# A change to a kernel

A Trainium2 kernel in raw Bass. Each change is traced through the code before it is run; then its result is given, and at the end why.

## The inputs

The reference program's inputs, by name, type and shape:

~~~text
x: float32 [8, 128, 128]
ctx_1024: float32 [8, 120, 128]
L0_attn_Wqkv: float32 [384, 128]
L0_attn_Wg: float32 [16, 128]
L0_attn_bg: float32 [16]
L0_attn_Wb: float32 [16, 128]
L0_attn_bb: float32 [16]
L0_attn_Wout: float32 [128, 128]
L0_xattn_Wq: float32 [128, 128]
L0_xattn_bq: float32 [128]
L0_xattn_Wk: float32 [128, 128]
L0_xattn_bk: float32 [128]
L0_xattn_Wv: float32 [128, 128]
L0_xattn_bv: float32 [128]
L0_xattn_Wo: float32 [128, 128]
L0_xattn_bo: float32 [128]
L0_ffn_W1: float32 [128, 512]
L0_ffn_b1: float32 [512]
L0_ffn_quantum_phases: float32 [512]
L0_ffn_quantum_weights_real: float32 [512]
L0_ffn_quantum_weights_imag: float32 [512]
L0_ffn_W2: float32 [512, 128]
L0_ffn_b2: float32 [128]
L1_attn_W_in: float32 [128, 512]
L1_attn_b_in: float32 [512]
L1_attn_W_x: float32 [256, 32]
L1_attn_b_x: float32 [32]
L1_attn_W_dt: float32 [256, 256]
L1_attn_b_dt: float32 [256]
L1_attn_W_out: float32 [256, 128]
L1_attn_b_out: float32 [128]
L1_attn_A_log: float32 [256, 16]
L1_attn_D_param: float32 [256]
L1_xattn_gamma_media: float32 [128]
L1_xattn_beta_media: float32 [128]
L1_xattn_gamma_lat: float32 [128]
L1_xattn_beta_lat: float32 [128]
L1_xattn_Wq: float32 [128, 1024]
L1_xattn_bq: float32 [1024]
L1_xattn_Wkv: float32 [128, 2048]
L1_xattn_bkv: float32 [2048]
L1_xattn_Wo: float32 [1024, 128]
L1_xattn_bo: float32 [128]
L1_ffn_W_r: float32 [128, 128]
L1_ffn_W_k: float32 [128, 128]
L1_ffn_W_v: float32 [128, 128]
L1_ffn_mu_r: float32 [128]
L1_ffn_mu_k: float32 [128]
~~~

## The kernel

This version passes the check below. Parts that the changes do not touch are left out, as marked.

~~~python
from contextlib import ExitStack
import numpy as np
import concourse.bass as bass
from concourse import mybir
F32 = mybir.dt.float32
BF16 = mybir.dt.bfloat16
ALU = mybir.AluOpType
ACT = mybir.ActivationFunctionType
AX = mybir.AxisListType
P = 128
B, T, D = 8, 128, 128
BT = B * T
HB = B // 2
BANK = 512
H, DH = 16, 8
C = 8
NC = T // C
# ... lines 18 to 25 left out
XH = 8
KV = TC + T
EPS = 1e-5
TWO_PI = float(2 * np.pi)
# ... lines 30 to 55 left out
def decoder(nc, first, x, early, context, fold, late, rows, out):
    with ExitStack() as ctx:
        sems = {}
        def S(name):
            name = RIDES[name][0] if name in RIDES else name
            if name not in sems:
                sems[name] = ctx.enter_context(nc.semaphore(name))
            return sems[name]
        def after(name, n):
            return S(name), RIDES[name][1] + n
# ... lines 66 to 73 left out
        def W(name):
            pack, at, w = where[name]
            return tiles[pack][:, at:at + w]
        row_in = sb("rows_in", [P, len(ROWS), D])
        pick = sb("pick_wide", [3 * 2 * NS, 2 * NS, P], BF16)
        ident = W("ident")
# ... lines 80 to 87 left out
        fold_qk = sb("fold_qk", [P, XH, D])
        fold_vo = sb("fold_vo", [P, XH, D])
        fold_bq = sb("fold_bq", [P, XH])
        fold_bo = sb("fold_bo", [P, D])
# ... lines 92 to 103 left out
        ps = ctx.enter_context(nc.psum_tensor("ps", [P, 8 * BANK], F32))
# ... lines 105 to 117 left out
        def bank(k, n=1):
            return ps[:, k * BANK:(k + n) * BANK]
# ... lines 120 to 122 left out
        qkvt = A(B * (3 * D + 2 * H)).rearrange("p (n b h) -> p n b h", b=B, h=H)
# ... lines 124 to 126 left out
        sub_t = A(NC * 2 * DH * C)
        solved = A.at
        A.at = 0
        u_terms = A(2 * C * DH * (DH + 1)).rearrange("p (n t i j) -> p n t i j", n=2, t=C, i=DH)
# ... lines 131 to 137 stand in the diff
        norm2 = A(2 * T)
        inv = A(2 * T)
        K = A(T * DH).rearrange("p (t j) -> p t j", j=DH)
        Q = A(T * DH).rearrange("p (t j) -> p t j", j=DH)
        gates = A(2 * T)
        decay = A(T * C).rearrange("p (c t i) -> p c t i", t=C, i=C)
        bdecay = A(T * C).rearrange("p (c t i) -> p c t i", t=C, i=C)
        gcum = A(T).rearrange("p (c t) -> p c t", t=C)
        bgcum = A(T).rearrange("p (c t) -> p c t", t=C)
        low = A(T * C).rearrange("p (c t i) -> p c t i", t=C, i=C)
        att = A(T * C).rearrange("p (c t i) -> p c t i", t=C, i=C)
        X = A(T * 2 * DH).rearrange("p (c t n) -> p c t n", t=C, n=2 * DH)
        U = A(T * DH).rearrange("p (c t i) -> p c t i", t=C, i=DH)
        state = A(NC * DH * DH).rearrange("p (c i j) -> p c i j", i=DH, j=DH)
        Qg = A(T * DH).rearrange("p (c t j) -> p c t j", t=C, j=DH)
        NR = NC // 2
        gram = A.at
        prod_o = A(2 * NR * DH * C * DH)
        gram_k = arena[:, gram:gram + NC * DH * C * (C - 1) // 2]
        gram_q = arena[:, gram + NC * DH * C * (C - 1) // 2:gram + NC * DH * C * C]
        osb, ot = K.rearrange("p t j -> p (t j)"), Q.rearrange("p t j -> p (t j)")
# ... lines 159 to 168 stand in the diff
        s2_q = A(BT)
        s2_max, s2_den, s2_rden = A(B * H), A(B * H), A(B * H)
        s2_e, s2_p = A(B * NK), A(B * NK)
        s2_pT, s2_oT = A(BT), A(BT)
# ... lines 173 to 176 left out
        s3_th, s3_n, s3_sin, s3_cf, s3_bias = (sb(f"s3_{name}", [P, n * NF])[:] for name, n in
                                               (("th", 2), ("n", 2), ("sin", 2), ("cf", 1), ("bias", 1)))
# ... lines 179 to 199 left out
        s5_q = A(XH * BT).rearrange("p (h t) -> p h t", h=XH)
# ... lines 201 to 211 left out
        def within_chunk(tt, c):
            return tt(prod_a[:, :, c % NR].rearrange("p j t i -> p t i j"), att[:, c].unsqueeze(2).to_broadcast([P, C, DH, C]),
                      U[:, c].rearrange("p j i -> p i j").unsqueeze(1).to_broadcast([P, C, DH, C]), ALU.mult)
        def substitute(tt, then, room, first_chunk, end, i):
            n, left, cs = end - first_chunk, C - 1 - i, slice(first_chunk, end)
            terms = room[:, 0:n * left * 2 * DH].rearrange("p (c t n) -> p c t n", c=n, t=left)
# ... lines 218 to 223 stand in the diff
            soon = 3 * D + 2 * H + 2 + BT // 2
            sp.dma_start(tiles["first"][:, 0:soon], first[:, 0:soon]).then_inc(S("first_in"), 16)
            sp.dma_start(tiles["first"][:, soon:], first[:, soon:]).then_inc(S("second_in"), 16)
            sp.dma_start(xres[:], x).then_inc(S("x_in"), 16)
# ... lines 228 to 237 left out
        def _(ve):
            count = [0]
            def step(ins):
                count[0] += 1
                ins.then_inc(S("vector_step"), 1)
            def join():
                ve.wait_ge(S("vector_step"), count[0])
            def then(ins):
                step(ins)
                join()
            tt, stt, ts = nc.vector.tensor_tensor, nc.vector.scalar_tensor_tensor, nc.vector.tensor_scalar
            def add_residual(n, g, acc):
                h = slice(g * HB, (g + 1) * HB)
# ... lines 251 to 256 left out
            def norms(halves):
                last = None
                for n, g, src, dst, make in halves:
# ... lines 260 to 266 left out
                    last = (n, g, batches, src, dst)
# ... lines 268 to 271 left out
            def statistics(batches, src):
                for b in batches:
                    step(nc.vector.bn_stats(stats[:, b], src[:, b]))
                join()
                for b in batches:
                    step(nc.vector.bn_aggr(mv[:, b], stats[:, b]))
                join()
            def norm_finish(n, part, batches, src, dst):
                ve.wait_ge(S("rstd"), halves(n, part))
                for b in batches:
                    ts(dst[:, b], src[:, b], mv[:, b, 0:1], rstd[:, b:b + 1],
                       ALU.subtract, ALU.mult).then_inc(S("normed"), 1)
                ve.wait_ge(S("normed"), normed(n, batches[-1] + 1))
            for b in range(1, B, 2):
                ve.wait_ge(S("qkv_mm"), b + 1)
                nc.vector.tensor_copy(qkvt[:, :, b], bank(b)[:, 0:3 * D + 2 * H].rearrange("p (n h) -> p n h", h=H)).then_inc(S("qkv_odd"), 1)
            for n in range(2):
                h = slice(n * T, (n + 1) * T)
                ve.wait_ge(S("square"), n + 1)
                nc.vector.tensor_reduce(norm2[:, h], square[:, n * T * DH:(n + 1) * T * DH].rearrange("p (t j) -> p t j", j=DH),
                                        AX.X, ALU.add).then_inc(S("square_sum"), 1)
                ve.wait_ge(S("square_sum"), n + 1)
                ts(norm2[:, h], norm2[:, h], 1e-24, None, ALU.max).then_inc(S("floored"), 1)
            for n, dst in ((0, K), (1, Q)):
                h = slice(n * T, (n + 1) * T)
                ve.wait_ge(S("norm_root"), n + 1)
                then(nc.vector.reciprocal(inv[:, h], norm2[:, h]))
                tt(dst, bank(2 * n, 2).rearrange("p (j t) -> p t j", j=DH),
# ... lines 300 to 308 stand in the diff
            at, rows_k = 0, []
            for t in range(1, C):
                n = NC * t * DH
                rows_k.append(gram_k[:, at:at + n].rearrange("p (c i j) -> p c i j", i=t, j=DH))
                at += n
                step(tt(rows_k[-1], Kc[:, :, t:t + 1, :].to_broadcast([P, NC, t, DH]), Kp[:, :, 0:t, :], ALU.mult))
            join()
            ve.wait_ge(S("cleared"), 4)
            for t in range(1, C):
                step(nc.vector.tensor_reduce(low[:, :, t, 0:t], rows_k[t - 1], AX.X, ALU.add))
            ve.wait_ge(S("decayed"), 4)
# ... lines 320 to 329 stand in the diff
            ve.wait_ge(S("solved"), 1)
            ve.wait_ge(S("state_zero"), 1)
            ve.wait_ge(*after("kend_ps", 1))
            need = [0, 0]
            def half_step(g, ins):
                step(ins)
                need[g] = count[0]
            def half_join(g):
                ve.wait_ge(S("vector_step"), need[g])
            rows_i = [slice(0, DH // 2), slice(DH // 2, DH)]
# ... lines 340 to 351 stand in the diff
                                        state[:, c, h].unsqueeze(1).to_broadcast([P, C, HI, DH]), ALU.mult))
                    ve.wait_ge(S("u0_laid"), c)
                    for g, h in enumerate(rows_i):
                        half_join(g)
                        nc.vector.tensor_reduce(U[:, c, :, h], ut[:, :, h], AX.X, ALU.add).then_inc(S("u_ready"), 1)
                if c + 1 < NC:
# ... lines 358 to 364 stand in the diff
                                        ALU.mult))
                    ve.wait_ge(S("s_laid"), c + 1)
                    for g, h in enumerate(rows_i):
                        half_join(g)
                        nc.vector.tensor_reduce(state[:, c + 1, h], st[:, h], AX.X, ALU.add).then_inc(S("state_ready"), 1)
# ... lines 370 to 374 left out
            step(within_chunk(tt, c))
            ve.wait_ge(S("prods"), 2 * c + 1)
            step(nc.vector.tensor_reduce(parts[:, 0], prod_s[:, :, c % NR].rearrange("p j t i -> p t i j"), AX.X, ALU.add))
            join()
            then(nc.vector.tensor_reduce(parts[:, 1], prod_a[:, :, c % NR].rearrange("p j t i -> p t i j"), AX.X, ALU.add))
            tt(osb.rearrange("p (i t) -> p t i", i=DH)[:, c * C:], parts[:, 0], parts[:, 1], ALU.add).then_inc(S("osb_last"), 1)
            for n in range(2):
                ve.wait_ge(S("key0_mm"), n + 1)
                stt(key0[:, n * HB:(n + 1) * HB],
                    bank(n)[:, 0:HB * TC].rearrange("p (b t) -> p b t", b=HB)[:, :, 0:NK], W("bk0"),
                    W("mask_k").unsqueeze(1).to_broadcast([P, HB, NK]), ALU.add, ALU.mult).then_inc(S("key0"), 1)
# ... lines 386 to 388 left out
            for n in range(2):
                ve.wait_ge(S("val0_mm"), n + 1)
                tt(val0[0:NK, n * HB:(n + 1) * HB], bank(2 + n)[0:NK].rearrange("p (b c) -> p b c", b=HB),
                   W("mask_v")[0:NK].unsqueeze(1).to_broadcast([NK, HB, D]), ALU.mult).then_inc(S("val0"), 1)
# ... lines 393 to 397 left out
            for b in range(B):
                step(nc.vector.bn_stats(cstats[0:TC, b], cr[0:TC, b]))
            join()
            for b in range(B):
                step(nc.vector.bn_aggr(cmv[0:TC, b], cstats[0:TC, b]))
            join()
            ts(cveps[0:TC], cmv[0:TC, :, 1], EPS, None, ALU.add).then_inc(S("ctx_var"), 1)
            def by_head(ap, g):
                return ap[:, g * HB:(g + 1) * HB].unsqueeze(2).to_broadcast([P, HB, NM, H])
            s2m, s2d, s2r = (ap.rearrange("p (b h) -> p b h", h=H) for ap in (s2_max, s2_den, s2_rden))
            s2e, s2p = (ap.rearrange("p (b m h) -> p b m h", b=B, h=H) for ap in (s2_e, s2_p))
            for g in range(2):
                h = slice(g * HB, (g + 1) * HB)
                ve.wait_ge(S("score0"), (g + 1) * HB)
                sc = bank(2 + g).rearrange("p (b n) -> p b n", b=HB)[:, :, 0:NK]
                then(nc.vector.tensor_reduce(s2m[:, h], sc.rearrange("p b (m h) -> p b h m", h=H), AX.X, ALU.max))
                tt(s2e[:, h], sc.rearrange("p b (m h) -> p b m h", h=H), by_head(s2m, g),
                   ALU.subtract).then_inc(S("score0_shift"), 1)
            for g in range(2):
                h = slice(g * HB, (g + 1) * HB)
                ve.wait_ge(S("exp0"), g + 1)
                then(nc.vector.tensor_reduce(s2d[:, h], s2e[:, h].rearrange("p b m h -> p b h m"), AX.X, ALU.add))
# ... lines 420 to 422 left out
            for b in range(B):
                ts(kv_ctx[0:TC, b], cr[0:TC, b], cmv[0:TC, b, 0:1], crstd[0:TC, b:b + 1],
                   ALU.subtract, ALU.mult).then_inc(S("ctx_norm"), 1)
            norms(stage_norms(2, 2))
            def fraction(k):
# ... lines 428 to 432 left out
                stt(turns, whole, ROUND, turns, ALU.subtract, ALU.subtract).then_inc(S("fraction"), 1)
# ... lines 434 to 534 left out
            for k in range(2 * B):
# ... lines 536 to 538 left out
                tt(pr, pr, s5_rden[:, k % 2].unsqueeze(2).to_broadcast([P, 4, KV]), ALU.mult).then_inc(S("prob5"), 1)
# ... lines 540 to 561 left out
            for part, (first, last) in enumerate(PARTS):
# ... lines 563 to 569 left out
        def _(po):
            count = [0]
            def step(ins):
                count[0] += 1
                ins.then_inc(S("pool_step"), 1)
            def join():
                po.wait_ge(S("pool_step"), count[0])
            def then(ins):
                step(ins)
                join()
            tt, ts = nc.gpsimd.tensor_tensor, nc.gpsimd.tensor_scalar
            nc.gpsimd.memset(low, 0.0).then_inc(S("cleared"), 1)
# ... lines 582 to 585 left out
            step(nc.gpsimd.memset(decay.rearrange("p c t i -> p c (t i)")[:, :, 0::C + 1], 1.0))
# ... lines 587 to 589 left out
            po.wait_ge(S("gates"), 2)
            for t in range(1, C):
                ins = tt(decay[:, :, t, 0:t], decay[:, :, t - 1, 0:t],
                         alpha[:, :, t:t + 1].to_broadcast([P, NC, t]), ALU.mult)
# ... lines 594 to 597 left out
            tt(gcum, decay[:, :, :, 0], alpha[:, :, 0:1].to_broadcast([P, NC, C]), ALU.mult).then_inc(S("decayed"), 1)
            po.wait_ge(S("decayed"), 2)
            then(tt(bgcum, gcum, beta, ALU.mult))
            ts(bgcum, bgcum, -1.0, None, ALU.mult).then_inc(S("decayed"), 1)
            tt(bdecay, decay, beta.unsqueeze(3).to_broadcast([P, NC, C, C]), ALU.mult).then_inc(S("decayed"), 1)
            po.wait_ge(S("decayed"), 4)
            po.wait_ge(S("unit"), 1)
            tt(X[:, :, :, DH:], K.rearrange("p (c t) j -> p c t j", t=C),
               bgcum.unsqueeze(3).to_broadcast([P, NC, C, DH]), ALU.mult).then_inc(S("w_start"), 1)
            po.wait_ge(S("unit"), 2)
            Kc = K.rearrange("p (c t) j -> p c t j", t=C)
            Qc = Q.rearrange("p (c t) j -> p c t j", t=C)
            at = 0
            for t in range(C):
                n = NC * (t + 1) * DH
                tt(gram_q[:, at:at + n].rearrange("p (c i j) -> p c i j", i=t + 1, j=DH),
                   Qc[:, :, t:t + 1, :].to_broadcast([P, NC, t + 1, DH]), Kc[:, :, 0:t + 1, :],
                   ALU.mult).then_inc(S("gram_q"), 1)
                at += n
# ... lines 617 to 631 stand in the diff
            join()
            po.wait_ge(S("unit"), 2)
            po.wait_ge(S("solved"), 1)
            for c in range(NC):
# ... lines 636 to 639 left out
                tt(prod_s[:, :, c % NR].rearrange("p j t i -> p t i j"), Qg[:, c].unsqueeze(2).to_broadcast([P, C, DH, DH]),
                   state[:, c].unsqueeze(1).to_broadcast([P, C, DH, DH]), ALU.mult).then_inc(S("prods"), 1)
                if c < NC - 1:
                    if c:
                        po.wait_ge(S("u_ready"), 2 * c)
                    else:
                        po.wait_ge(*after("u_first", 1))
                    within_chunk(tt, c).then_inc(S("prods"), 1)
            def power(n, g):
                h = slice(g * HB, (g + 1) * HB)
                po.wait_ge(S("var"), halves(n, g))
                tt(rstd[:, h], veps[:, h], mhalf[:, h], ALU.pow).then_inc(S("rstd"), 1)
            def residual(n, g, bias):
                h = slice(g * HB, (g + 1) * HB)
                po.wait_ge(S("normed"), normed(n - 1, (g + 1) * HB))
                tt(xres[:, h], xrow[:, (n - 1) % 2, h], bias.unsqueeze(1).to_broadcast([P, HB, D]),
                   ALU.add).then_inc(S("residual"), 1)
            po.wait_ge(S("late_in"), 16)
            step(ts(s3_th[:, 0:NF], W("theta"), 1.0, None, ALU.mult))
            step(ts(s3_th[:, NF:], W("theta"), TWO_PI / 4, None, ALU.add))
            join()
            then(ts(s3_n, s3_th, 1 / TWO_PI, ROUND, ALU.mult, ALU.add))
            then(ts(s3_n, s3_n, ROUND, None, ALU.subtract))
            then(ts(s3_sin, s3_n, 6.28125, None, ALU.mult))
            then(tt(s3_th, s3_th, s3_sin, ALU.subtract))
            then(ts(s3_sin, s3_n, TWO_PI - 6.28125, None, ALU.mult))
            then(tt(s3_th, s3_th, s3_sin, ALU.subtract))
# ... lines 667 to 672 left out
            po.wait_ge(S("fold_bo_sum"), 1)
            tt(fold_bo[:], fold_bo[:], row_in[:, ROWS.index("bo1")], ALU.add).then_inc(S("fold_bo"), 1)
# ... lines 675 to 681 left out
            step(tt(s3_n[:, 0:NF], s3_sin[:, NF:], W("w_re"), ALU.mult))
            step(tt(s3_n[:, NF:], s3_sin[:, 0:NF], W("w_im"), ALU.mult))
# ... lines 684 to 695 left out
            for n in range(NH):
                ts(diag_d[:, n], ident, W("d_skip")[:, n:n + 1], None, ALU.mult).then_inc(S("diag_d"), 1)
            po.wait_ge(S("normed"), normed(3))
            nc.gpsimd.memset(fade.rearrange("p n (b t) -> p (n b) t", t=T)[:, :, 0:1], 0.0).then_inc(S("fade_zero"), 1)
            def between(k):
                if k == 1:
                    po.wait_ge(S("dt_exp"), 2)
                    step(ts(dtu[:, 1], dt_e[:, 1], 1.0, 1.0, ALU.mult, ALU.add))
                if k == 2:
                    join()
                    step(ts(dtu[:, 1], dtu[:, 1], 1.0, -1.0, ALU.mult, ALU.add))
                if k == 4:
                    join()
                    step(tt(dtu[:, 1], dt_e[:, 1], dtu[:, 1], ALU.subtract))
                if k == 5:
                    join()
                    po.wait_ge(S("dt_relu"), 2)
                    step(tt(dt[:, 1], dt[:, 1], dtu[:, 1], ALU.add))
# ... lines 714 to 720 left out
                if k == 10:
                    po.wait_ge(S("ctx_norm"), B)
                    po.wait_ge(S("rows_in"), 16)
                    step(tt(kv_ctx[0:TC], kv_ctx[0:TC],
                            row_in[0:TC, ROWS.index("g_med")].unsqueeze(1).to_broadcast([TC, B, D]), ALU.mult))
                if k == 12:
                    join()
                    tt(kv_ctx[0:TC], kv_ctx[0:TC], row_in[0:TC, ROWS.index("be_med")].unsqueeze(1).to_broadcast([TC, B, D]),
# ... lines 729 to 736 left out
            for g in range(2):
                power(4, g)
                h = slice(g * HB, (g + 1) * HB)
# ... lines 740 to 744 left out
            for g in range(2):
                residual(5, g, fold_bo[:])
            po.wait_ge(S("turned"), 4 * B)
            po.wait_ge(S("normed"), normed(7))
            then(tt(kv_lat[:], kv_lat[:], row_in[:, ROWS.index("g_lat")].unsqueeze(1).to_broadcast([P, B, D]), ALU.mult))
            tt(kv_lat[:], kv_lat[:], row_in[:, ROWS.index("be_lat")].unsqueeze(1).to_broadcast([P, B, D]),
# ... lines 751 to 755 left out
            for n in (5, 6):
                for part, (first, last) in enumerate(PARTS):
# ... lines 758 to 760 left out
        def _(ac):
            act = nc.scalar.activation
            tables = [0]
            def table_of(function):
                if tables[0]:
                    ac.wait_ge(S("table"), tables[0])
                act(table[:], ident[:, 0:1], function).then_inc(S("table"), 1)
                tables[0] += 1
            def columns_out(n, g):
                ac.wait_ge(S("turned"), (n - 1) * B + HB * (g + 1))
                act(xcol[:, g * HB:(g + 1) * HB], bank(6 + g).rearrange("p (b t) -> p b t", b=HB),
                    ACT.Copy).then_inc(S("xcol"), 1)
            for b in range(0, B, 2):
                ac.wait_ge(S("qkv_mm"), b + 1)
# ... lines 775 to 781 stand in the diff
                    bank(2 * n, 2).rearrange("p (j t) -> p j t", j=DH), ACT.Square).then_inc(S("square"), 1)
            for n in range(2):
                ac.wait_ge(S("floored"), n + 1)
                h = slice(n * T, (n + 1) * T)
# ... lines 786 to 798 stand in the diff
            ac.wait_ge(S("k_end"), 1)
            act(kend_ps, Kend, ACT.Copy).then_inc(S("kend_ps"), 1)
            ac.wait_ge(S("cleared"), 4)
            at = 0
            for t in range(C):
                k, n = (6, at) if t < C - 1 else (7, 0)
                ac.wait_ge(S("att_mm"), 1 if t < C - 1 else 2)
                act(att[:, :, t, 0:t + 1], bank(k)[:, n:n + NC * (t + 1)].rearrange("p (c i) -> p c i", i=t + 1),
                    ACT.Copy).then_inc(S("att_raw"), 1)
                at += NC * (t + 1)
            def outputs_out(g):
                n = (NR - g) * C
                ac.wait_ge(S("o_mm"), NR * (g + 1) - g)
# ... lines 812 to 827 stand in the diff
                    act(u_terms[:, c % 2, :, :, DH], X[:, c, :, 0:DH], ACT.Copy).then_inc(S("u0_laid"), 1)
                    ac.wait_ge(S("state_ready"), 2 * c)
                else:
                    ac.wait_ge(S("state_zero"), 1)
                act(s_terms[:, c % 2, :, :, C], state[:, c], ACT.Copy, scale=gcum[:, c, C - 1:C]).then_inc(S("s_laid"), 1)
            ac.wait_ge(S("u_ready"), 2 * (NC - 3))
            act(u_terms[:, (NC - 1) % 2, :, :, DH], X[:, NC - 1, :, 0:DH], ACT.Copy).then_inc(S("u0_laid"), 1)
# ... lines 835 to 837 left out
            act(ot.rearrange("p (n i) -> p i n", i=DH)[:, 0:4],
                bank(6).rearrange("p (i n) -> p i n", i=4), ACT.Copy).then_inc(S("o_rows"), 1)
            ac.wait_ge(S("o_cols_mm"), HB)
            act(otT[:, 0:512], bank(4), ACT.Copy).then_inc(S("o_cols"), 1)
            for g in range(2):
                columns_out(1, g)
                ac.wait_ge(S("q0_mm"), g + 1)
                act(s2_q[:, g * 512:(g + 1) * 512], bank(g), ACT.Identity, bias=W("bq0")).then_inc(S("q0"), 1)
# ... lines 846 to 851 left out
            for g in range(2):
                ac.wait_ge(S("probT0_mm"), HB * (g + 1))
                act(s2_pT[0:NK, g * 512:(g + 1) * 512], bank(4 + g)[0:NK], ACT.Copy).then_inc(S("probT0"), 1)
            for g in range(2):
                ac.wait_ge(S("o0_mm"), HB * (g + 1))
                act(s2_oT[:, g * 512:(g + 1) * 512], bank(g), ACT.Identity, bias=W("bv0")).then_inc(S("o0"), 1)
            def angle(k, blocks=(0, 1)):
                for m in blocks:
                    f = 2 * (k % 2) + m
                    ac.wait_ge(S("hid_mm"), 2 * k + m + 1)
                    act(s3_ang[:, k, m * 512:(m + 1) * 512], bank(s3_banks[k] + m), ACT.Identity,
                        bias=s3_bias[:, f:f + 1], scale=0.1 / TWO_PI).then_inc(S("angle"), 1)
            def rectified(k):
                for m in range(2):
                    f = 2 * (k % 2) + m
                    ac.wait_ge(S("gated"), 2 * k + m + 1)
                    act(s3_act[:, f, k // 2 * 512:(k // 2 + 1) * 512], s3_ang[:, k, m * 512:(m + 1) * 512], ACT.Relu,
                        bias=W("b1")[:, f:f + 1]).then_inc(S("act3"), 1)
# ... lines 870 to 883 left out
            for g in range(2):
                for n in range(NH):
# ... lines 886 to 888 left out
                    act(u4[:, n, g * 512:(g + 1) * 512], bank(2 * g + n), ACT.Silu,
                        bias=W("b_in")[:, n:n + 1]).then_inc(S("u_in"), 1)
            table_of(ACT.Exp)
            for g in range(2):
                ac.wait_ge(S("xdbl_mm"), g + 1)
                act(bc_f[0:32, g * 512:(g + 1) * 512], bank(4 + g)[0:32], ACT.Identity,
                    bias=W("b_x")[0:32]).then_inc(S("xdbl"), 1)
# ... lines 896 to 898 left out
            act(na, na, ACT.Copy, scale=-1.0).then_inc(S("neg_a"), 1)
            def softplus_parts(n, k):
                ac.wait_ge(S("dt_mm"), n + 1)
                act(dt_e[:, n], bank(k, 2), ACT.Abs, bias=W("b_dt")[:, n:n + 1]).then_inc(S("dt_abs"), 1)
                act(dt[:, n], bank(k, 2), ACT.Relu, bias=W("b_dt")[:, n:n + 1]).then_inc(S("dt_relu"), 1)
# ... lines 904 to 906 left out
            def softplus_log(n):
                ac.wait_ge(S("dt_exp"), n + 1)
                act(dt_l, dt_e[:, n], ACT.Ln, bias=1.0).then_inc(S("dt_log"), 1)
# ... lines 910 to 918 left out
            def wide_c(k):
                if k >= 2:
                    ac.wait_ge(S("read_out"), k - 1)
                for g in range(2):
                    ac.wait_ge(S("c_mm"), 2 * k + g + 1)
                    act(c_wide[:, k % 2, g * 512:(g + 1) * 512], bank(2), ACT.Copy).then_inc(S("c_wide"), 1)
# ... lines 925 to 934 left out
            for k in range(NK4):
                if k == NS + 1:
                    for g in range(2):
                        ac.wait_ge(S("y0_mm" if g == 0 else "seen_used"), 1 if g == 0 else NS)
                        act(yg[:, 0, g * 512:(g + 1) * 512], bank(g), ACT.Copy).then_inc(S("y0_out"), 1)
# ... lines 940 to 947 left out
                if 7 <= k < 7 + 2 * NH:
                    j = k - 7
                    ac.wait_ge(S("z_mm"), j + 1)
                    act(gz[:, j // 2, j % 2 * 512:(j % 2 + 1) * 512], bank(3), ACT.Copy).then_inc(S("z_out"), 1)
            ac.wait_ge(S("z_out"), 2 * NH)
            for n in range(NH):
                act(gz[:, n], gz[:, n], ACT.Silu, bias=W("b_in")[:, NH + n:NH + n + 1]).then_inc(S("gz"), 1)
            for g in range(2):
                ac.wait_ge(S("ctxT5_mm"), HB * (g + 1))
                act(kvT[:, g * HB:(g + 1) * HB, 0:TC], bank(g).rearrange("p (b t) -> p b t", b=HB)[:, :, 0:TC],
                    ACT.Copy).then_inc(S("kvT_ctx"), 1)
            for g in range(2):
                ac.wait_ge(S("fold_vo_mm"), 4 * (g + 1))
                act(fold_vo[:, 4 * g:4 * g + 4], bank(2 + g).rearrange("p (h c) -> p h c", h=4), ACT.Copy).then_inc(S("fold_vo"), 1)
            def latents_out(g):
                ac.wait_ge(S("turned"), 3 * B + HB * (g + 1))
                act(kvT[:, g * HB:(g + 1) * HB, TC:], bank(6 + g).rearrange("p (b t) -> p b t", b=HB), ACT.Identity,
                    bias=W("be_lat"), scale=W("g_lat")).then_inc(S("kvT_lat"), 1)
            def queries_out(g, k):
                for h in range(XH):
                    ac.wait_ge(S("q5_mm"), g * XH + h + 1)
                    act(s5_q[:, h, g * 512:(g + 1) * 512], bank(k + h % 4), ACT.Identity,
                        bias=fold_bq[:, h:h + 1]).then_inc(S("q5"), 1)
            def exponentials(k):
# ... lines 972 to 974 left out
                for h in range(4):
                    act(s5_p[:, k % 2, h], bank(2 * (k % 2), 2).rearrange("p (h n) -> p h n", h=4)[:, h, 0:KV],
                        ACT.Exp, bias=s5_max[:, k % 2, h:h + 1], scale=float(D) ** -0.5,
                        accum_out=s5_den[:, k % 2, h:h + 1]).then_inc(S("exp5"), 1)
            def turned_out(j):
# ... lines 980 to 982 left out
                act(s5_pT[0:TC, j % 2, 0], bank(4)[0:TC], ACT.Copy).then_inc(S("probT5_ctx"), 1)
            def mixed_out(j):
# ... lines 985 to 987 left out
                act(s5_z[:, j % 2], bank(6), ACT.Copy).then_inc(S("z5"), 1)
# ... lines 989 to 994 left out
            def columns6_out(part):
                first, last = PARTS[part]
                ac.wait_ge(S("turned"), 4 * B + last)
                act(xpad[:, first:last, 1:], bank(2 * part)[:, 0:(last - first) * T].rearrange("p (b t) -> p b t", t=T),
                    ACT.Copy).then_inc(S("xpad"), 1)
# ... lines 1000 to 1006 left out
            def sigmoid6(part):
                first, last = PARTS[part]
                ac.wait_ge(S("r6_mm"), last)
                act(gate6[:, first * T:last * T], bank(2 * part)[:, 0:(last - first) * T], ACT.Sigmoid).then_inc(S("recept"), 1)
# ... lines 1011 to 1021 left out
            table_of(ACT.Sigmoid)
# ... lines 1023 to 1030 left out
        def _(pe):
            mm, turn = nc.tensor.matmul, nc.tensor.transpose
            xT = W("xT").rearrange("p (b t) -> p b t", b=B)
            def stay_awake(n, k):
                for _ in range(n):
                    mm(bank(k)[:, 0:256], ident, W("xT")[:, 0:256], start=True, stop=True)
            def turn_half(n, g):
                for b in range(g * HB, (g + 1) * HB):
                    pe.wait_ge(S("normed"), normed(n, b + 1))
                    turn(bank(6, 2)[:, b * T:(b + 1) * T], xrow[:, n % 2, b], ident).then_inc(S("turned"), 1)
            pe.wait_ge(S("first_in"), 16)
            for b in range(B):
                if b == HB:
                    pe.wait_ge(S("second_in"), 16)
                mm(bank(b)[:, 0:3 * D + 2 * H], xT[:, b], W("w_qkvgb"), start=True, stop=True).then_inc(S("qkv_mm"), 1)
# ... lines 1046 to 1073 stand in the diff
                pe.wait_ge(S("gram_q"), C - 1 + k)
                for j in range(DH):
                    ins = mm(bank(6 + k)[:, 0:end - at], ident, gram_j[:, at:end, j], start=(j == 0), stop=(j == DH - 1))
                ins.then_inc(S("att_mm"), 1)
            pe.wait_ge(S("att_raw"), C)
            for c in range(0, NC - 1, 2):
                n_c = min(2, NC - 1 - c)
                at = c % NR * C * DH
                for n, pr in enumerate((prod_s, prod_a)):
                    pe.wait_ge(S("prods"), 2 * (c + n_c - 1) + n + 1)
                    for j in range(C):
                        ins = mm(bank(6 + c // NR)[:, at:at + n_c * C * DH], ident,
# ... lines 1086 to 1088 left out
            pe.wait_ge(S("fold_qk"), 2)
# ... lines 1090 to 1092 left out
            for g in range(2):
                mm(bank(g)[:, 0:HB * TC], W("wk0"), W("ctxT")[:, g * HB * TC:(g + 1) * HB * TC],
# ... lines 1095 to 1097 left out
            for i in range(DH):
                turn(bank(6, 2)[:, i * P:(i + 1) * P], osb[:, i * T:(i + 1) * T], ident).then_inc(S("o_rows_mm"), 1)
            for g in range(2):
                for b in range(g * HB, (g + 1) * HB):
                    ins = mm(bank(2, 2)[0:NK, b * D:(b + 1) * D], cT[:, b, 0:NK], W("wv0"), start=True, stop=True)
                ins.then_inc(S("val0_mm"), 1)
            pe.wait_ge(S("fold_bq"), 1)
            pe.wait_ge(S("fold_bo_sum"), 1)
            pe.wait_ge(S("o_rows"), 1)
            pe.wait_ge(S("o_rows_second"), 1)
            for b in range(B):
                turn(bank(4, 2)[:, b * T:(b + 1) * T], ot[:, b * D:(b + 1) * D], ident).then_inc(S("o_cols_mm"), 1)
            for b in range(B):
                if b % HB == 0:
                    pe.wait_ge(S("o_cols_second" if b else "o_cols"), 1)
                mm(bank(6, 2)[:, b * D:(b + 1) * D], otT[:, b * T:(b + 1) * T], W("w_out0"),
# ... lines 1114 to 1117 left out
            for g in range(2):
                turn_half(1, g)
                pe.wait_ge(S("xcol"), 0 + g + 1)
                mm(bank(g), W("wq0"), xcol[:, g * HB:(g + 1) * HB], start=True, stop=True).then_inc(S("q0_mm"), 1)
            for b in range(B):
                if b % HB == 0:
                    pe.wait_ge(S("q0"), b // HB + 1)
                mm(bank(2, 2)[:, b * T:b * T + NK], s2_q[:, b * T:(b + 1) * T], key0[:, b],
                   start=True, stop=True).then_inc(S("score0"), 1)
            stay_awake(6, 0)
            for b in range(B):
                if b % HB == 0:
                    pe.wait_ge(S("prob0"), b // HB + 1)
                turn(bank(4, 2)[0:NK, b * T:(b + 1) * T], s2_p[:, b * NK:(b + 1) * NK], ident).then_inc(S("probT0_mm"), 1)
            for b in range(B):
                if b % HB == 0:
                    pe.wait_ge(S("probT0"), b // HB + 1)
                mm(bank(0, 2)[:, b * T:(b + 1) * T], val0[0:NK, b], s2_pT[0:NK, b * T:(b + 1) * T],
                   start=True, stop=True).then_inc(S("o0_mm"), 1)
            for b in range(B):
                if b % HB == 0:
                    pe.wait_ge(S("o0"), b // HB + 1)
                mm(bank(2, 2)[:, b * D:(b + 1) * D], s2_oT[:, b * T:(b + 1) * T], W("wo0"),
# ... lines 1141 to 1143 left out
            def hidden(k, blocks=(0, 1)):
                g = k // 2
                pe.wait_ge(S("xcol"), 2 + g + 1)
                for m in blocks:
                    f = 2 * (k % 2) + m
                    mm(bank(s3_banks[k] + m), W("w1")[:, f * P:(f + 1) * P], xcol[:, g * HB:(g + 1) * HB],
                       start=True, stop=True).then_inc(S("hid_mm"), 1)
            def project3(g):
                pe.wait_ge(S("act3"), NF * (g + 1))
                for b in range(g * HB, (g + 1) * HB):
                    for f in range(NF):
                        ins = mm(bank(0, 2)[:, b * D:(b + 1) * D], s3_act[:, f, b * T:(b + 1) * T], w2[:, f],
# ... lines 1156 to 1168 left out
            def project4(n, g, k, sem):
                mm(bank(k), W("w_in")[:, n * P:(n + 1) * P], xcol[:, g * HB:(g + 1) * HB],
                   start=True, stop=True).then_inc(S(sem), 1)
# ... lines 1172 to 1253 left out
            for b in range(B):
                turn(bank(0, 2)[:, b * T:b * T + TC], kv_ctx[0:TC, b], ident[0:TC, 0:TC]).then_inc(S("ctxT5_mm"), 1)
            for h in range(XH):
                mm(bank(2, 2)[:, h * D:(h + 1) * D], fv[:, h], fo[:, h], start=True, stop=True).then_inc(S("fold_vo_mm"), 1)
            stay_awake(10, 6)
            def turn_latents(g):
                for b in range(g * HB, (g + 1) * HB):
                    pe.wait_ge(S("normed"), normed(7, b + 1))
                    turn(bank(6, 2)[:, b * T:(b + 1) * T], kv_lat[:, b], ident).then_inc(S("turned"), 1)
            def queries(g, k):
                pe.wait_ge(S("kvT_lat"), g + 1)
                for h in range(XH):
                    if h >= 4:
                        pe.wait_ge(S("q5"), g * XH + h - 3)
# ... lines 1268 to 1281 left out
            def turn6(part):
                first, last = PARTS[part]
                for b in range(first, last):
                    pe.wait_ge(S("normed"), normed(5, b + 1))
                    turn(bank(2 * part)[:, (b - first) * T:(b - first + 1) * T], xrow[:, 1, b], ident).then_inc(S("turned"), 1)
# ... lines 1287 to 1301 left out
            def turn_probabilities(k):
# ... lines 1303 to 1306 left out
                for h in range(4):
                    turn(bank(4)[0:TC, h * T:(h + 1) * T], s5_p[:, k % 2, h, 0:TC], ident).then_inc(S("probT5_mm"), 1)
                    turn(bank(5)[:, h * T:(h + 1) * T], s5_p[:, k % 2, h, TC:], ident).then_inc(S("probT5_mm"), 1)
            def mix_context(j):
# ... lines 1311 to 1319 left out
                mm(bank(6), kv_lat[:, b], s5_pT[:, j % 2, 1], start=False, stop=True).then_inc(S("z5_mm"), 1)
            pe.wait_ge(S("q5"), XH)
# ... lines 1322 to 1324 left out
            pe.wait_ge(S("q5"), 2 * XH)
# ... lines 1326 to 1354 left out
def layout(i):
# ... lines 1356 to 1368 left out
    v = {
        "xT": i["x"].transpose(2, 0, 1).reshape(P, BT),
        "w_qkvgb": np.concatenate([i["L0_attn_Wqkv"].reshape(3, H, DH, D).transpose(3, 0, 2, 1).reshape(D, 3 * D), i["L0_attn_Wg"].T, i["L0_attn_Wb"].T], 1),
        "gate_bias": np.stack([np.tile(i["L0_attn_bg"], B), np.tile(i["L0_attn_bb"], B)], 1),
# ... lines 1373 to 1414 left out
~~~

## The check

Each version is built for the chip and then run in the instruction-level simulator with its race detector on. The run must end, and the outputs must be finite and agree with the reference within bounds. A version can fail by a data race, a semaphore race, a deadlock, NaN or inf, wrong values, a read of memory that it has not written, or a refusal by the build. The simulator fills memory that was never written with NaN and refuses most reads of bytes that still belong to an earlier tile.

## Change 1, to the kernel above

~~~diff
--- before.py
+++ after.py
@@ -131,7 +131,7 @@
         s_terms = A(2 * DH * DH * (C + 1)).rearrange("p (n i j t) -> p n i j t", n=2, i=DH, j=DH)
         A.at = max(A.at, solved)
         Kend = A(T * DH).rearrange("p (c t j) -> p c t j", t=C, j=DH)
-        NP = 2
+        NP = 4
         sub_p = A(NP * 2 * DH * C)
         assert A.at <= end
         A.at = end
@@ -159,10 +159,11 @@
         otT = low.rearrange("p c t i -> p (c t i)")
         alpha = gates[:, 0:T].rearrange("p (c t) -> p c t", t=C)
         beta = gates[:, T:2 * T].rearrange("p (c t) -> p c t", t=C)
-        w_ps = bank(0, 2).rearrange("p (c t j) -> p c t j", t=C, j=DH)
-        w_last_ps = bank(4)[:, 0:NP * C * DH].rearrange("p (c t j) -> p c t j", t=C, j=DH)
-        k_ps = bank(2, 2).rearrange("p (t j) -> p t j", j=DH)
-        kend_ps = bank(2, 2).rearrange("p (c t j) -> p c t j", t=C, j=DH)
+        X_ps = bank(2, 4).rearrange("p (c t n) -> p c t n", t=C, n=2 * DH)
+        v_ps, w_ps = X_ps[:, :, :, 0:DH], X_ps[:, :, :, DH:]
+        k_ps = bank(0, 2).rearrange("p (t j) -> p t j", j=DH)
+        kend_ps = bank(0, 2).rearrange("p (c t j) -> p c t j", t=C, j=DH)
+        own, lent = slice(0, NC - NP), slice(NC - NP, NC)
         prods = prod_o.rearrange("p (n j c t i) -> p n j c t i", n=2, j=DH, c=NR, t=C)
         prod_s, prod_a = prods[:, 0], prods[:, 1]
         A = Arena()
@@ -218,6 +219,12 @@
             then(tt(terms, low[:, cs, i + 1:, i:i + 1].to_broadcast([P, n, left, 2 * DH]),
                     X[:, cs, i:i + 1, :].to_broadcast([P, n, left, 2 * DH]), ALU.mult))
             return tt(X[:, cs, i + 1:, :], X[:, cs, i + 1:, :], terms, ALU.subtract)
+        def substitute_ps(tt, then, i):
+            n, left = NC - NP, C - 1 - i
+            terms = sub_t[:, 0:n * left * 2 * DH].rearrange("p (c t n) -> p c t n", c=n, t=left)
+            then(tt(terms, low[:, own, i + 1:, i:i + 1].to_broadcast([P, n, left, 2 * DH]),
+                    X_ps[:, own, i:i + 1].to_broadcast([P, n, left, 2 * DH]), ALU.mult))
+            return tt(X_ps[:, own, i + 1:], X_ps[:, own, i + 1:], terms, ALU.subtract)
         block = ctx.enter_context(nc.Block())
         @block.sync
         def _(sp):
@@ -300,9 +307,12 @@
                    inv[:, h].unsqueeze(2).to_broadcast([P, T, DH]), ALU.mult).then_inc(S("unit"), 1)
             ve.wait_ge(S("gates"), 2)
             ve.wait_ge(S("v_turned"), 1)
-            tt(X[:, :, :, 0:DH], bank(4, 2).rearrange("p (j c t) -> p c t j", j=DH, t=C),
-               beta.unsqueeze(3).to_broadcast([P, NC, C, DH]), ALU.mult).then_inc(S("beta_v"), 1)
             ve.wait_ge(S("unit"), 2)
+            raw = bank(6, 2).rearrange("p (j c t) -> p c t j", j=DH, t=C)
+            tt(v_ps[:, own], raw[:, own], beta[:, own].unsqueeze(3).to_broadcast([P, NC - NP, C, DH]),
+               ALU.mult).then_inc(S("beta_v"), 1)
+            tt(X[:, lent, :, 0:DH], raw[:, lent], beta[:, lent].unsqueeze(3).to_broadcast([P, NP, C, DH]),
+               ALU.mult).then_inc(S("beta_v"), 1)
             ve.wait_ge(*after("k_ps", 1))
             Kc = K.rearrange("p (c t) j -> p c t j", t=C)
             Kp = k_ps.rearrange("p (c t) j -> p c t j", t=C)
@@ -320,10 +330,10 @@
             join()
             tt(low, low, bdecay, ALU.mult).then_inc(S("low_ready"), 1)
             ve.wait_ge(S("low_ready"), 1)
-            ve.wait_ge(S("w_start"), 1)
-            ve.wait_ge(S("beta_v"), 1)
+            ve.wait_ge(*after("w_ps", 1))
+            ve.wait_ge(S("beta_v"), 2)
             for i in range(C - 1):
-                ins = substitute(tt, then, sub_t, 0, NC - NP, i)
+                ins = substitute_ps(tt, then, i)
                 if i < C - 2:
                     then(ins)
             ins.then_inc(S("solved"), 1)
@@ -340,12 +350,12 @@
             HI = DH // 2
             for c in range(NC):
                 ut, st = u_terms[:, c % 2], s_terms[:, c % 2]
-                if c == 1:
-                    ve.wait_ge(*after("w_ps", 1))
+                if c == 0:
+                    ve.wait_ge(*after("u_first", 1))
                 if c == NC - NP:
                     ve.wait_ge(*after("w_ps", 2))
                 if c:
-                    wc = w_ps[:, c] if c < NC - NP else w_last_ps[:, c - NC + NP]
+                    wc = w_ps[:, c]
                     for g, h in enumerate(rows_i):
                         ve.wait_ge(S("state_ready"), 2 * (c - 1) + g + 1)
                         half_step(g, tt(ut[:, :, h, 0:DH], wc.unsqueeze(2).to_broadcast([P, C, HI, DH]),
@@ -358,7 +368,7 @@
                     for g, h in enumerate(rows_i):
                         if c:
                             ve.wait_ge(S("u_ready"), 2 * (c - 1) + g + 1)
-                        uc = U[:, c, :, h] if c else X[:, 0, :, h]
+                        uc = U[:, c, :, h]
                         half_step(g, tt(st[:, h, :, 0:C],
                                         uc.rearrange("p t i -> p i t").unsqueeze(2).to_broadcast([P, HI, DH, C]),
                                         kend_ps[:, c].rearrange("p t j -> p j t").unsqueeze(1).to_broadcast([P, HI, DH, C]),
@@ -617,15 +627,15 @@
             po.wait_ge(S("square_sum"), 2)
             po.wait_ge(S("v_turned"), 1)
             tt(Kend, Kc, decay[:, :, C - 1, :].unsqueeze(3).to_broadcast([P, NC, C, DH]), ALU.mult).then_inc(S("k_end"), 1)
-            step(tt(Qg, Qc, gcum.unsqueeze(3).to_broadcast([P, NC, C, DH]), ALU.mult))
             po.wait_ge(S("low_ready"), 1)
             po.wait_ge(S("w_start"), 1)
-            po.wait_ge(S("beta_v"), 1)
+            po.wait_ge(S("beta_v"), 2)
             for i in range(C - 1):
                 ins = substitute(tt, then, sub_p, NC - NP, NC, i)
                 if i < C - 2:
                     then(ins)
             ins.then_inc(S("solved_last"), 1)
+            step(tt(Qg, Qc, gcum.unsqueeze(3).to_broadcast([P, NC, C, DH]), ALU.mult))
             po.wait_ge(S("att_raw"), C)
             tt(att, att, decay, ALU.mult).then_inc(S("att_ready"), 1)
             po.wait_ge(S("att_ready"), 1)
@@ -775,7 +785,7 @@
                 act(qkvt[:, :, b], bank(b)[:, 0:3 * D + 2 * H].rearrange("p (n h) -> p n h", h=H), ACT.Copy).then_inc(S("qkv_even"), 1)
             ac.wait_ge(S("gates_turned"), 1)
             for n, dst in enumerate((gates[:, 0:T], gates[:, T:])):
-                act(dst, bank(6)[:, n * T:(n + 1) * T], ACT.Sigmoid, bias=W("gate_bias")[:, n:n + 1]).then_inc(S("gates"), 1)
+                act(dst, bank(4)[:, n * T:(n + 1) * T], ACT.Sigmoid, bias=W("gate_bias")[:, n:n + 1]).then_inc(S("gates"), 1)
             for n in range(2):
                 ac.wait_ge(S("kq_turned"), n + 1)
                 act(square[:, n * T * DH:(n + 1) * T * DH].rearrange("p (t j) -> p j t", j=DH),
@@ -786,13 +796,15 @@
                 act(norm2[:, h], norm2[:, h], ACT.Sqrt).then_inc(S("norm_root"), 1)
             ac.wait_ge(S("unit"), 2)
             act(k_ps, K, ACT.Copy).then_inc(S("k_ps"), 1)
+            ac.wait_ge(S("w_start"), 1)
+            act(w_ps[:, own], X[:, own, :, DH:], ACT.Copy).then_inc(S("w_ps"), 1)
             for g in range(2):
                 ac.wait_ge(S("fold_qk_mm"), 4 * (g + 1))
-                act(fold_qk[:, 4 * g:4 * g + 4], bank(g).rearrange("p (h c) -> p h c", h=4), ACT.Copy).then_inc(S("fold_qk"), 1)
+                act(fold_qk[:, 4 * g:4 * g + 4], bank(6 + g).rearrange("p (h c) -> p h c", h=4), ACT.Copy).then_inc(S("fold_qk"), 1)
             ac.wait_ge(S("fold_bo_mm"), 1)
-            act(fold_bo[:], bank(5)[:, 0:D], ACT.Copy).then_inc(S("fold_bo_sum"), 1)
+            act(fold_bo[:], bank(7)[:, 0:D], ACT.Copy).then_inc(S("fold_bo_sum"), 1)
             ac.wait_ge(S("fold_bq_mm"), 1)
-            act(fold_bq[:], bank(4)[:, 0:XH], ACT.Copy).then_inc(S("fold_bq"), 1)
+            act(fold_bq[:], bank(6)[:, 0:XH], ACT.Copy).then_inc(S("fold_bq"), 1)
             ac.wait_ge(S("late_in"), 16)
             act(pick[:], W("pick")[0:96].unsqueeze(2).to_broadcast([96, 2 * NS, P]), ACT.Copy).then_inc(S("pick"), 1)
             ac.wait_ge(S("low_ready"), 1)
@@ -812,16 +824,16 @@
                 act(osb.rearrange("p (i t) -> p i t", i=DH)[:, :, g * NR * C:g * NR * C + n],
                     bank(6 + g)[:, 0:n * DH].rearrange("p (t i) -> p i t", i=DH), ACT.Copy).then_inc(S("osb"), 1)
             ac.wait_ge(S("solved"), 1)
-            act(U[:, 0], X[:, 0, :, 0:DH], ACT.Copy).then_inc(S("u_first"), 1)
+            act(U[:, 0], v_ps[:, 0], ACT.Copy).then_inc(S("u_first"), 1)
+            act(X[:, 1:NC - NP, :, 0:DH], v_ps[:, 1:NC - NP], ACT.Copy).then_inc(S("u_first"), 1)
             for c in range(NC - 1):
                 if c == NC - 2:
                     outputs_out(0)
                 if c == 1:
-                    ac.wait_ge(S("fold_qk"), 2)
-                    act(w_ps[:, 0:NC - NP], X[:, 0:NC - NP, :, DH:], ACT.Copy).then_inc(S("w_ps"), 1)
+                    ac.wait_ge(*after("u_first", 2))
                 if c == NC - NP - 1:
                     ac.wait_ge(S("solved_last"), 1)
-                    act(w_last_ps, X[:, NC - NP:, :, DH:], ACT.Copy).then_inc(S("w_ps"), 1)
+                    act(w_ps[:, lent], X[:, lent, :, DH:], ACT.Copy).then_inc(S("w_ps"), 1)
                 if c:
                     if c >= 3:
                         ac.wait_ge(S("u_ready"), 2 * (c - 2))
@@ -1046,28 +1058,30 @@
             pe.wait_ge(S("qkv_even"), B // 2)
             pe.wait_ge(S("qkv_odd"), B // 2)
             for m in range(2):
-                ins = turn(bank(6)[:, m * T:(m + 1) * T], qkvt[:, 3 * DH + m].rearrange("p b h -> p (b h)"), ident)
+                ins = turn(bank(4)[:, m * T:(m + 1) * T], qkvt[:, 3 * DH + m].rearrange("p b h -> p (b h)"), ident)
             ins.then_inc(S("gates_turned"), 1)
-            for n, (k, sem) in enumerate(((1, "kq_turned"), (0, "kq_turned"), (2, "v_turned"))):
+            for n, (k, sem) in ((0, (1, "kq_turned")), (1, (0, "kq_turned")), (3, (2, "v_turned"))):
                 for j in range(DH):
                     ins = turn(bank(2 * n, 2)[:, j * T:(j + 1) * T],
                                qkvt[:, k * DH + j].rearrange("p b h -> p (b h)"), ident)
                 ins.then_inc(S(sem), 1)
             pe.wait_ge(S("fold_in"), 16)
-            pe.wait_ge(S("unit"), 2)
+            pe.wait_ge(S("beta_v"), 2)
             fq, fk = (W(n).rearrange("p (h c) -> p h c", h=XH) for n in ("wq1T", "wk1T"))
             fv, fo = (W(n).rearrange("p (h c) -> p h c", h=XH) for n in ("wv1T", "wo1"))
             for h in range(XH):
-                mm(bank(0, 2)[:, h * D:(h + 1) * D], fq[:, h], fk[:, h], start=True, stop=True).then_inc(S("fold_qk_mm"), 1)
-            pe.wait_ge(S("beta_v"), 1)
+                mm(bank(6, 2)[:, h * D:(h + 1) * D], fq[:, h], fk[:, h], start=True, stop=True).then_inc(S("fold_qk_mm"), 1)
+            pe.wait_ge(S("fold_qk"), 2)
             for h in range(XH):
-                ins = mm(bank(4)[:, h:h + 1], fk[:, h], W("bq1")[:, h:h + 1], start=True, stop=True)
+                ins = mm(bank(6)[:, h:h + 1], fk[:, h], W("bq1")[:, h:h + 1], start=True, stop=True)
             ins.then_inc(S("fold_bq_mm"), 1)
             for h in range(XH):
-                ins = mm(bank(5)[:, 0:D], W("bv1")[:, h:h + 1].to_broadcast([P, P]), fo[:, h],
+                ins = mm(bank(7)[:, 0:D], W("bv1")[:, h:h + 1].to_broadcast([P, P]), fo[:, h],
                          start=(h == 0), stop=(h == XH - 1))
             ins.then_inc(S("fold_bo_mm"), 1)
             pe.wait_ge(S("gates"), 2)
+            pe.wait_ge(S("fold_bq"), 1)
+            pe.wait_ge(S("fold_bo_sum"), 1)
             cells = NC * C * (C - 1) // 2
             gram_j = gram_q.rearrange("p (n j) -> p n j", j=DH)
             for k, (at, end) in enumerate(((0, cells), (cells, cells + NC * C))):
~~~

### Trace

1. Hunks in order.
- `NP` 2 to 4: `sub_p` doubles.
- PSUM names: `X_ps` takes banks 2 to 5, `k_ps`/`kend_ps` banks 0 and 1; `own` is chunks 0 to 11, `lent` 12 to 15.
- New `substitute_ps` on `X_ps`, `low`, `sub_t`.
- Vector: `beta_v` becomes two writes (`v_ps[:, own]`, `X[:, lent]`) from banks 6 and 7.
- Vector solve: waits on `w_ps` 1 and `beta_v` 2, then `substitute_ps`.
- Recurrence: `u_first` wait at c = 0, `wc = w_ps[:, c]`, `uc = U[:, c, :, h]`.
- Pool: `Qg` moves behind the lent solve; `beta_v` 2.
- ScalarE: gates from bank 4, early `w_ps`, folds from banks 6 and 7, two `u_first` copies, late `w_ps[:, lent]`.
- TensorE: turns and folds change banks; fold waits change.

2. Space. `sub_p` goes from 2*2*8*8 = 256 to 512 floats. The two term arrays take 1152 each, so 2304; `Kend` adds 1024 (3328), and `sub_p` ends at 3840 if `solved` is no higher than 2304. `end` and the place of `sub_t` are set on lines left out. The growth is 1 KiB per partition, and nothing printed contradicts the assert. Pool already waits `square_sum` 2 and `v_turned` 1 before `Kend`, and `sub_p` is written later on the same queue.

3. Shapes. `X_ps` needs 16*8*16 = 2048 floats, exactly four banks. Each chunk takes 128 columns: chunks 0-3 are in bank 2, 4-7 in bank 3, 8-11 in bank 4 and 12-15 in bank 5. In `substitute_ps` at i = 0, n = 12 and left = 7 give 1344 floats of `sub_t`, within 2048; at i = 6 it is 192. Each `tt` has one PSUM and one SBUF input. The Trainium skill (PSUM) allows VectorE at most one PSUM tensor input and fp32 writes there, so the operands are legal.

4. Does the gates turn in bank 4 survive? TensorE puts gates in bank 4, K in 0-1, Q in 2-3, V in 6-7. Vector's first write to banks 2-4 follows `gates` 2 and `unit` 2. Those cover ScalarE's sigmoids and Vector's own K and Q reads; ScalarE's squares precede the norms behind `unit`. No earlier contents are lost.

5. How does `w_ps` reach PSUM? ScalarE runs `ac.wait_ge(S("unit"), 2)`, `act(k_ps, K...)`, `ac.wait_ge(S("w_start"), 1)`, then `act(w_ps[:, own], X[:, own, :, DH:]...)`. `w_start` comes from Pool's product into X's w half, after `decayed` 4 and `unit` 1. So the source is written, and Pool's lent solve never alters the `own` part.

6. What does Vector do meanwhile? After `unit` 2 it issues `tt(v_ps[:, own], raw[:, own], ...)`, incrementing `beta_v`. Its columns are n = 0..7 of each cell; ScalarE's are n = 8..15. The bytes differ, yet chunk 0 of both is in bank 2, chunk 5 in bank 3 and chunk 11 in bank 4, over all 128 partitions.

7. Is there an edge between those two writes? From Vector to ScalarE the edge would be `beta_v`, but ScalarE waits only for `unit` and `w_start`. Pool produces `w_start` before its own `beta_v` wait, so nothing carries it transitively. From ScalarE to Vector, the wait `after("w_ps", 1)` stands after the `v_ps` write, just before the solve. `fold_qk_mm`, which does depend on `beta_v`, is awaited by ScalarE only after the `w_ps` copy. No path exists either way. The Trainium skill (PSUM) says that two different engines on one bank and quadrant collide even at disjoint columns, and that the guard must be by bank. This is an unordered bank conflict.

8. Could timing hide it? Vector's write covers 768 elements per partition and starts just after `unit` 2; ScalarE first copies 1024 elements for `k_ps`. The first may finish in time, but an unordered pair remains for a detector that follows semaphores and banks.

9. Does the solve stay separate? During `substitute_ps`, Vector uses banks 2-4 after `w_ps` 1. TensorE folds use 6 and 7 after `beta_v` 2, when both raw reads are done. `fold_qk` 2 guards the bank 6 and 7 reuse, then `fold_bq` and `fold_bo_sum` guard `att_mm`. ScalarE takes bo then bq, which TensorE has both produced: no cycle.

10. Recurrence. At c = 0 Vector waits `u_first` 1 and reads `U[:, 0]`, written from solved `v_ps[:, 0]`. The second copy fills X for chunks 1..11 before `u0_laid` reads it; ScalarE waits for it at c = 1. At c = 11 ScalarE copies lent w into bank 5 while Vector reads bank 4 or lower; at c = 12 Vector waits `w_ps` 2. For c = 15 the same bank 5 serves. These close.

11. The waits use `RIDES` offsets from lines left out. `w_ps` 1 now precedes `kend_ps` and the first `u_first`; whether those names share a counter cannot be seen, so no finding follows.

12. Pool: `Qg` is stepped after `solved_last`, and the later `join()` covers it before `prod_s`. `Qc` and `gcum` are not rewritten in between. Ordered.

13. What of the next user of banks 0 and 1? TensorE writes `mm(bank(g)[:, 0:HB * TC], W("wk0")...)`. Its printed predecessor waits reach `prods` 30, which means `u_ready` 28, chunk 14's U. Formerly these banks held w for chunks up to 13, all read by then. Now bank 1 holds `kend_ps[:, 14]` (columns 896 to 959 of the pair), read by Vector for state 15 after U 14. The printed waits do not cover that read; lines 1086 to 1092 are partly left out, so this is a second possible conflict, unproved.

14. Forecast: values, shapes and the wait graph hold as far as printed. The leading fault is step 7: Vector's `v_ps[:, own]` write and ScalarE's `w_ps[:, own]` write share banks 2 to 4 with no ordering. Step 13 points to the same kind of failure. A data race by bank conflict is expected; the uncertainty is whether a disjoint-column pair is reported.

Verdict before the run: it fails with a data race (chance of passing: 30 in 100).

### Result

The version failed with a data race.

~~~text
PsumBankConflict: PSUM bank conflict (core 0): Activation WRITE(ps) and the earlier DVE WRITE(ps) both use PSUM bank 2, partitions 0-31, and nothing orders them: the earlier instruction is DVE instruction #13 and engine Activation is only synchronized with DVE instructions through #12.
Prior Instruction I-96 : DVE TensorTensor wait:S[unit]>=2 out=[dt.float32@ps_set+1024:[[4096, 128], [16, 96], [1, 8]]] in=[dt.float32@ps_set+3072:[[4096, 128], [1, 96], [128, 8]], dt.float32@arena_set+8064:[[27000, 128], [1, 96], [0, 8]]] op=AluOpType.mult  update:S[beta_v]++1
Current Instruction I-1727 : ACT Activation wait:S[w_start]>=1 out=[dt.float32@ps_set+1032:[[4096, 128], [16, 96], [1, 8]]] in=[dt.float32@arena_set+12552:[[27000, 128], [16, 96], [1, 8]], 0, 1, 0] func=ActivationFunctionType.Copy  update:S[qkv_even]++1
~~~

## Trying a fix

Step 7 found it: the earlier DVE write I-96 is `v_ps[:, own]`, Activation's I-1727 is `w_ps[:, own]`, both in bank 2. ScalarE needs `beta_v` 1 first. Step 13's `kend_ps[:, 14]` read likewise needs `state_ready` 30 before TensorE reuses bank 1.

~~~diff
--- before.py
+++ after.py
@@ -798,4 +798,5 @@
             act(k_ps, K, ACT.Copy).then_inc(S("k_ps"), 1)
             ac.wait_ge(S("w_start"), 1)
+            ac.wait_ge(S("beta_v"), 1)
             act(w_ps[:, own], X[:, own, :, DH:], ACT.Copy).then_inc(S("w_ps"), 1)
             for g in range(2):
@@ -1105,4 +1106,5 @@
             pe.wait_ge(S("u_ready"), 2 * (NC - 1))
             cT = W("ctxT").rearrange("p (b t) -> p b t", b=B)
+            pe.wait_ge(S("state_ready"), 2 * (NC - 1))
             for g in range(2):
                 mm(bank(g)[:, 0:HB * TC], W("wk0"), W("ctxT")[:, g * HB * TC:(g + 1) * HB * TC],
~~~

The first `beta_v` increment completes Vector's write to banks 2 to 4, and Vector reaches it without needing `w_ps`, so no cycle arises. The 15 states give 30 `state_ready` increments, and their products need no later matmul. The space total is unchanged. The remaining risk is a hidden fault in left-out lines: the `RIDES` offsets for `w_ps` and `u_first`, or another bank reuse. A pass is likely but not certain. Chance of passing: 77 in 100.

The patched version passed the check.

The run confirms that the patched version passes; it was not run on a chip. The `beta_v` wait cures the reported conflict. The sentence that the `kend_ps[:, 14]` read "likewise needs `state_ready` 30" is false. The context of the patch shows `pe.wait_ge(S("u_ready"), 2 * (NC - 1))` already in front of the `wk0` matmuls. Vector gives `u_ready` 30 with chunk 15's U, for which it has waited for `state_ready` 30, and so for the products that read `kend_ps[:, 14]`. The added `state_ready` wait orders nothing new.

## Why change 1 failed

The rule that decides the case stands in the Trainium skill (PSUM): accesses by two engines to one bank and quadrant must be ordered, even at disjoint columns. By that page an overlap on a chip raises `PSUM_COLLISION`, and colliding ScalarE or VectorE writes are mostly dropped. Whether the two overlap on every chip run is not known.

Before the change, Vector wrote `beta_v`'s product into `X` in SBUF, and w went to banks 0 and 1 and, for the last two chunks, bank 4, so the two writes shared no bank.

The trace in hindsight. Step 7 decided the case, after step 6 had placed both writes in banks 2 to 4. Steps 6 and 7 hold.

The result settles step 14's doubt: a pair at disjoint columns is reported. On step 11, the message shows that the `w_ps` copy increments `qkv_even`; the offsets rest on left-out lines, and the patched version passes with them. Step 13's second conflict does not exist, and step 14 is wrong to lean on it: the `u_ready` 30 wait, which the trace could not see and the patch's context prints, already orders that read. Step 2 left the total open, and the patched version builds with the same `NP = 4`.

To carry over. When a change moves accesses of two engines, reads or writes, into PSUM, list the banks and 32-partition quadrants of each and find a semaphore path between the two accesses wherever they share a bank and quadrant, since disjoint columns do not separate them. An edge on an earlier instruction of the same engine, here `unit`, does not cover the write after it.
